# A change to a kernel

A Trainium2 kernel in raw Bass. Each change is traced through the code before it is run; then its result is given, and at the end why.

## The inputs

From the reference program:

~~~python
kernel_name = 'mk_adj_resnorm_d2_adj_r2_696db3'
~~~

The reference program's inputs, by name, type and shape:

~~~text
x: float32 [128, 128, 256]
adj: float32 [128, 128]
L0_gnn_weight: float32 [256, 256]
L0_gnn_bias: float32 [256]
L1_gnn_w3_w: float32 [256, 512]
L1_gnn_w3_b: float32 [256]
L1_gnn_u3_w: float32 [256, 256]
L1_gnn_u3_b: float32 [256]
L1_gnn_w4_w: float32 [256, 512]
L1_gnn_w4_b: float32 [256]
L1_gnn_w5_w: float32 [256, 512]
L1_gnn_w5_b: float32 [256]
L1_gnn_u5_w: float32 [256, 256]
L1_gnn_u5_b: float32 [256]
~~~

## The kernel

This version passes the check below. Parts that the changes do not touch are left out, as marked.

~~~python
from contextlib import ExitStack
import concourse.bass as bass
from concourse import mybir
F32 = mybir.dt.float32
F32R = mybir.dt.float32r
ALU = mybir.AluOpType
ACT = mybir.ActivationFunctionType
P = 128
G = 4
C = 2
Q = 32
BLOCKS = P // Q
STEPS = 3
EPS = 1e-5
def gnn_kernel(nc, x, adj_t, w0, b0, w3_t, w4_t, w5_t, u3_t, u5_t, biases, out):
    B, N, D = x.shape
    assert N == P and D == C * P and B % G == 0
    GROUPS = B // G
    COLS = G * N
    WIDE = C * COLS
    RUN = G * Q
    MOVED = 16 * BLOCKS
    X_RING = 4
    H_RING = 8
    NAT_RING = 8
    FOUR = 4
    ROUND = FOUR * STEPS
    SLOTS = GROUPS * STEPS
    LAST = GROUPS - 1
    def at(s):
        return FOUR * (s // ROUND) + s % FOUR, s % ROUND // FOUR
    def slot_of(g, t):
        return ROUND * (g // FOUR) + FOUR * t + g % FOUR
# ... lines 34 to 39 stand in the diff
    SUM = {g: PRODUCT[g] + 1 for g in LATER}
    MEASURE = {g: PRODUCT[g] + 2 for g in LATER}
    NORM = {g: PRODUCT[g] + 3 for g in LATER}
    BLOCKS_AT = {g: 6 if g == FOUR else NORM[g] for g in LATER}
    def group_at(s, stage, behind=0):
        for g in LATER:
            if stage[g] + behind == s:
                return g
        return None
    def turned_in_a_blocks(g):
# ... lines 50 to 55 stand in the diff
        return [g for g in range(LAST) if output_slot(g) + (offset if g < LATE else last_offset) == s]
    def early_output_at(s, offset):
        return [g for g in output_at(s, offset) if g < LATE]
    SUM_UP = 1
    MEAN, SPREAD, RESULT, STORE = 3, 4, 4, 5
    LAST_RESULT, LAST_STORE = 2, 3
    LATE = GROUPS - FOUR
    END = output_slot(LAST) + LAST_STORE
    MOVES = []
    for s in range(END + 1):
# ... lines 66 to 68 left out
    nth_move = {step: m for m, step in enumerate(MOVES)}
    x_groups = x.rearrange("(n b) m d -> n m b d", b=G)
    out_groups = out.rearrange("(n b) m d -> n m b d", b=G)
    with ExitStack() as ctx:
        def sb(name, shape, dt=F32):
            return ctx.enter_context(nc.sbuf_tensor(name, shape, dt))
        def sem(name):
            return ctx.enter_context(nc.semaphore(name))
        def some(n, make, name, *args):
            return [make(f"{name}_{'abcdefgh'[i]}", *args) for i in range(n)]
        def scratch(name):
# ... lines 80 to 86 stand in the diff
        minus_half, minus_one, eps = sb("minus_half", [P, G]), sb("minus_one", [P, G]), sb("eps", [P, G])
        w0_raw = sb("w0_raw", [P, C, D])
        w0_hi, w0_lo = sb("w0_hi", [P, C, D], F32R), sb("w0_lo", [P, C, D], F32R)
        NAMES = ("w4", "u3", "w5", "w3", "u5")
        gate_hi = {n: sb(f"{n}_hi", [P, C, D], F32R) for n in NAMES}
        gate_lo = {n: sb(f"{n}_lo", [P, C, D], F32R) for n in NAMES}
        x_in = some(X_RING, sb, "x_in", [P, G, D])
        ax_hi, ax_lo = sb("ax_hi", [P, C, COLS], F32R), sb("ax_lo", [P, C, COLS], F32R)
        h0_nat = some(NAT_RING, sb, "h0_nat", [P, BLOCKS, C, RUN])
        h0_blocks = sb("h0_blocks", [P, BLOCKS, C * RUN])
        h_t = some(H_RING, sb, "h_t", [P, BLOCKS, C, RUN])
        h_hi, h_lo = sb("h_hi", [P, C, COLS], F32R), sb("h_lo", [P, C, COLS], F32R)
        h_blocks = some(2, sb, "h_blocks", [P, BLOCKS, C * RUN])
        h_landed = some(2, sb, "h_landed", [P, BLOCKS, C, RUN])
        nat_hi, nat_lo = sb("nat_hi", [P, C, COLS], F32R), sb("nat_lo", [P, C, COLS], F32R)
        a_blocks, a_landed = sb("a_blocks", [P, BLOCKS, C, RUN]), sb("a_landed", [P, BLOCKS, C, RUN])
        a_hi, a_lo = some(2, sb, "a_hi", [P, C, COLS], F32R), some(2, sb, "a_lo", [P, C, COLS], F32R)
        rh = sb("rh", [P, C, COLS])
        rh_hi, rh_lo = sb("rh_hi", [P, C, COLS], F32R), sb("rh_lo", [P, C, COLS], F32R)
        z_sb, hv = sb("z_sb", [P, C, COLS]), sb("hv", [P, C, COLS])
        result = some(2, sb, "result", [P, G, D])
        def as_weights(buffer):
            return buffer[:, :, :].rearrange("p b (k o) -> p (b k) o", o=D)
# ... lines 110 to 112 left out
        def norm_buffers(name):
            return (sb(name + "_sums", [P, G, 6]), sb(name + "_meanvar", [P, G, 2]),
                    sb(name + "_var_eps_sb", [P, G]), sb(name + "_rstd_sb", [P, G]),
                    sb(name + "_mean_rstd", [P, G]), sb(name + "_shift", [P, G]))
        h0_norm, out_norm = norm_buffers("h0"), norm_buffers("out")
        def pass_buffers(name):
            return sb(name + "_total", [P, G]), sb(name + "_neg_mean", [P, G]), sb(name + "_spread", [P, G])
        x_pass, out_pass = pass_buffers("x"), pass_buffers("out")
        to_neg_mean, sixteen = sb("to_neg_mean", [P, G]), sb("sixteen", [P, G])
        h0_scratch, x_scratch = scratch("h0_scratch"), scratch("x_scratch")
        h_scratch, a_scratch = some(2, scratch, "h_scratch"), some(2, scratch, "a_scratch")
        def bank_pair(name):
            return ctx.enter_context(nc.psum_tensor(name, [P, C, COLS], F32))
        ps_r, ps_h, ps_a, ps_l = bank_pair("ps_r"), bank_pair("ps_h"), bank_pair("ps_a"), bank_pair("ps_l")
        first_state = {g: h_t[(g + 2) % H_RING] for g in (LAST - 1, LAST)}
        last_sum = a_blocks[:, :, :, :].rearrange("p j c x -> p (j c x)").rearrange("p (c x) -> p c x", c=C)
        last_result = x_in[LAST % X_RING]
# ... lines 130 to 133 left out
        def by_node(ps):
            return ps[:, :, :].rearrange("p c (b d) -> p (c b) d", d=D)
        def flat(tensor):
            return tensor[:, :, :].rearrange("p c x -> p (c x)")
        def flat_blocks(tensor):
            return tensor[:, :, :, :].rearrange("p j c x -> p (j c x)")
        def by_batch_and_chunk(tensor):
            return tensor[:, :, :].rearrange("p c (r n) -> p (c r) n", n=N)
        def in_batches(h0):
            return h0[:, :, :, :].rearrange("p i c x -> p (i c x)").rearrange("p (b d) -> p b d", d=D)
        def first_banks(g):
# ... lines 145 to 152 stand in the diff
            return tensor[:, :, :].rearrange("p c (j x) -> p c j x", j=BLOCKS)
        def result_rows(g):
            return h0_nat[g % NAT_RING] if g < LAST - 1 else h_landed[nth_move[g, STEPS - 1] % 2]
# ... lines 156 to 161 stand in the diff
        x_eps_added, x_rstd_ready, x_scaled = sem("x_eps_added"), sem("x_rstd_ready"), sem("x_scaled")
        out_summed, out_centred, out_spread_ready = sem("out_summed"), sem("out_centred"), sem("out_spread_ready")
        out_eps_added, out_rstd_ready, out_scaled = sem("out_eps_added"), sem("out_rstd_ready"), sem("out_scaled")
        half_biased = sem("half_biased")
        x_blocks_ready, x_written, x_moved = sem("x_blocks_ready"), sem("x_written"), sem("x_moved")
        xt_hi_ready, xt_lo_ready, xw_done = sem("xt_hi_ready"), sem("xt_lo_ready"), sem("xw_done")
        xw_hi_ready, xw_lo_ready = sem("xw_hi_ready"), sem("xw_lo_ready")
        x_loaded, out_stored = some(X_RING, sem, "x_loaded"), some(2, sem, "out_stored")
        h0_written, h0_moved = sem("h0_written"), sem("h0_moved")
        h0_again = {g: sem(f"h0_again_{g}") for g in (LAST - 1, LAST)}
# ... lines 172 to 175 left out
        w0_hi_ready, w0_ready = sem("w0_hi_ready"), sem("w0_ready")
# ... lines 177 to 180 left out
        ax_done, y_done, a_done = sem("ax_done"), sem("y_done"), sem("a_done")
        u_done, r_done, z_done, h_done = sem("u_done"), sem("r_done"), sem("z_done"), sem("h_done")
        ax_hi_ready, nat_hi_ready, h_hi_ready = sem("ax_hi_ready"), sem("nat_hi_ready"), sem("h_hi_ready")
# ... lines 184 to 186 left out
        ax_lo_ready, nat_lo_ready, h_lo_ready = sem("ax_lo_ready"), sem("nat_lo_ready"), sem("h_lo_ready")
# ... lines 188 to 199 left out
        x_biased = sem("x_biased")
# ... lines 201 to 205 left out
        def _(sp):
            def weights(w):
                return w.rearrange("(c p) o -> p c o", p=P)
            def load_gate(name, w):
                sp.dma_start(w_raw[name] if name in w_raw else u_raw[name], weights(w)).then_inc(gate_in[name], 16)
            def load(g):
                if g >= X_RING:
                    sp.wait_ge(h0_ready, g - X_RING + 1)
                sp.dma_start(x_in[g % X_RING][:, :, :], x_groups[g]).then_inc(x_loaded[g % X_RING], 16)
            def to_dram(dst, blocks, written):
                sp.dma_start(dst, blocks).then_inc(written, 16)
            def to_quadrants(landed, src, moved):
                by_target = src.rearrange("(i q) j e -> j q i e", q=Q)
                for to in range(BLOCKS):
                    sp.dma_start(landed[to * Q:(to + 1) * Q].rearrange("q i c x -> q i (c x)"),
                                 by_target[to]).then_inc(moved, 16)
            def write_a(s):
                n = s - FOUR
                half = n % 2
                sp.wait_ge(a_blocks_ready, n + 1)
                if n >= 2:
                    sp.wait_ge(a_moved[half], (n // 2) * MOVED)
                to_dram(a_scratch[half], a_blocks[:, :, :, :].rearrange("p j c x -> p j (c x)"), a_written[half])
            def read_a(s):
                n = s - FOUR
                half = n % 2
                sp.wait_ge(a_written[half], (n // 2 + 1) * 16)
                sp.wait_ge(a_lo_ready, s)
                to_quadrants(a_landed[:, :, :, :], a_scratch[half], a_moved[half])
            def write_h(m):
                half = m % 2
                sp.wait_ge(h_blocks_ready, m + 1)
                if m >= 2:
                    sp.wait_ge(h_moved[half], (m // 2) * MOVED)
                to_dram(h_scratch[half], h_blocks[half][:, :, :], h_written[half])
            def read_h(m):
                half = m % 2
                sp.wait_ge(h_written[half], (m // 2 + 1) * 16)
                if m >= 2:
                    g, t = MOVES[m - 2]
                    if t < STEPS - 1:
                        sp.wait_ge(nat_lo_ready, slot_of(g, t + 1) - FOUR + 1)
                    else:
                        sp.wait_ge(res_added, g + 1)
                to_quadrants(h_landed[half][:, :, :, :], h_scratch[half], h_moved[half])
            def write_h0(g):
                sp.wait_ge(h0_blocks_ready, g + 1)
                if g >= 1:
                    sp.wait_ge(h0_moved, g * MOVED)
                if g - 1 in h0_again:
                    sp.wait_ge(h0_again[g - 1], MOVED)
                to_dram(h0_scratch, h0_blocks[:, :, :], h0_written)
            def read_h0(g):
                sp.wait_ge(h0_written, (g + 1) * 16)
                if g >= H_RING:
                    sp.wait_ge(h_blocks_ready, nth_move[g - H_RING, STEPS - 1] + 1)
                to_quadrants(h_t[g % H_RING][:, :, :, :], h0_scratch, h0_moved)
            def read_h0_again(g):
                sp.wait_ge(h_blocks_ready, nth_move[g + 2 - H_RING, STEPS - 1] + 1)
                to_quadrants(first_state[g][:, :, :, :], h0_scratch, h0_again[g])
            def write_x(g):
                n = g - FOUR
                sp.wait_ge(x_blocks_ready, n + 1)
                if n >= 1:
                    sp.wait_ge(x_moved, n * MOVED)
                to_dram(x_scratch, flat_blocks(a_blocks).rearrange("p (i x) -> p i x", i=BLOCKS)
                        if turned_in_a_blocks(g) else h0_blocks[:, :, :], x_written)
            def read_x(g):
                sp.wait_ge(x_written, (g - FOUR + 1) * 16)
                if g >= H_RING:
                    sp.wait_ge(h_blocks_ready, nth_move[g - H_RING, STEPS - 1] + 1)
                to_quadrants(h_t[g % H_RING][:, :, :, :], x_scratch, x_moved)
            def store_last():
                for half, done in ((slice(0, G // 2), last_half), (slice(G // 2, G), last_out)):
                    sp.wait_ge(done, 1)
                    sp.dma_start(out_groups[LAST][:, half, :], last_result[:, half, :]).then_inc(last_stored, 16)
            def store(g):
                sp.wait_ge(out_ready, g + 1)
                sp.dma_start(out_groups[g], result[g % 2][:, :, :]).then_inc(out_stored[g % 2], 16)
# ... lines 285 to 291 stand in the diff
            load(3)
            load_gate("u3", u3_t)
            load_gate("w5", w5_t)
            load_gate("w3", w3_t)
            load_gate("u5", u5_t)
            sp.dma_start(bias_in[:, :, :], biases).then_inc(gate_bias_in, 16)
            write_h0(0)
            read_h0(0)
            load(4)
            load(5)
# ... lines 302 to 330 left out
            sp.wait_ge(out_stored[0], 16 * (GROUPS // 2))
            sp.wait_ge(out_stored[1], 16 * (GROUPS // 2 - 1))
            sp.wait_ge(last_stored, 32)
        @block.tensor
        def _(pe):
            def split_product(psum, name, hi, lo, start, stop, signal=None, wait=None, outputs=range(C)):
                w_hi, w_lo = gate_hi[name], gate_lo[name]
                for o in outputs:
                    for n, (w, v) in enumerate(((w_hi, hi), (w_lo, hi), (w_hi, lo))):
                        for c in range(C):
                            if wait is not None and o == 0:
                                wait(n, c)
                            mm = pe.matmul(psum[:, o, :], w[:, c, o * P:(o + 1) * P], v[:, c, :],
                                           start=start and n == 0 and c == 0, stop=stop and n == 2 and c == C - 1,
                                           skip_group_check=True)
                    if signal is not None:
# ... lines 347 to 363 stand in the diff
                                       adjt[:, :], start=True, stop=True)
# ... lines 365 to 375 stand in the diff
                mm.then_inc(y_done, 1)
            def first_product(g):
                pe.wait_ge(y_added, after(g - 1))
                pe.wait_ge(xt_lo_ready, g - FOUR + 1)
                hi, lo = by_batch_and_chunk(ax_hi), by_batch_and_chunk(ax_lo)
                for b in range(G):
                    for c in range(C):
                        for n, (v, w) in enumerate(((hi, w0_hi), (hi, w0_lo), (lo, w0_hi))):
                            mm = pe.matmul(by_node(ps_l)[:, b, :], v[:, b * C + c, :], w[:, c, :],
                                           start=n == 0 and c == 0, stop=n == 2 and c == C - 1,
                                           skip_group_check=True)
                mm.then_inc(xw_done, 1)
            def graph_of_product(g):
                pe.wait_ge(xw_lo_ready, g - FOUR + 1)
                for half in range(C):
                    for k, (w, v) in enumerate(((adj_hi, ax_hi), (adj_lo, ax_hi), (adj_hi, ax_lo))):
                        mm = pe.matmul(ps_l[:, half, :], w[:, :], v[:, half, :], start=k == 0, stop=k == 2,
                                       skip_group_check=True)
                mm.then_inc(y_done, 1)
            def graph_by_features(g):
                pe.wait_ge(h0_ready, g + 1)
                if g == 0:
                    pe.wait_ge(y_added, after(0))
# ... lines 399 to 401 left out
                for c in range(C):
                    for b in range(G):
                        mm = pe.matmul(ps_a[:, c, :].rearrange("p (j b e) -> p j b e", b=G, e=Q)[:, :, b, :],
# ... lines 405 to 407 left out
            def graph(s):
                n = s - FOUR
                if n < 0:
                    graph_by_features(s)
                    return
                pe.wait_ge(nat_hi_ready, n + 1)
                if n >= 1:
                    pe.wait_ge(a_blocks_ready, n)
                else:
                    pe.wait_ge(a_lo_ready, FOUR)
                for c in range(C):
                    for k, (w, v) in enumerate(((adj_hi, nat_hi), (adj_lo, nat_hi), (adj_hi, nat_lo))):
                        if c == 0 and k == 2:
                            pe.wait_ge(nat_lo_ready, n + 1)
                        mm = pe.matmul(ps_a[:, c, :], w[:, :], v[:, c, :], start=k == 0, stop=k == 2,
                                       skip_group_check=True)
                mm.then_inc(a_done, 1)
            def state_product(s):
# ... lines 426 to 430 left out
                if s == 0:
                    split_product(ps_r, "u3", h_hi, h_lo, False, True, r_done, h_parts)
                    return
                pe.wait_ge(z_ready, 2 * s)
                split_product(ps_r, "u3", h_hi, h_lo, True, False, None, h_parts, range(0, C - 1))
                split_product(ps_r, "u3", h_hi, h_lo, True, False, u_done, None, range(C - 1, C))
            def r_product(s):
# ... lines 438 to 443 left out
                if s == 0:
                    pe.wait_ge(gates_ready, 1)
                    split_product(ps_r, "w4", a_hi[half], a_lo[half], True, False, None, a_parts)
                else:
                    split_product(ps_r, "w4", a_hi[half], a_lo[half], False, True, r_done, a_parts)
            def candidate_product(s):
                half = s % 2
                if s == 0:
                    pe.wait_ge(gates_ready, 3)
                    pe.wait_ge(y_added, after(2))
                else:
                    pe.wait_ge(hv_ready, 2 * s)
                split_product(ps_h, "w5", a_hi[half], a_lo[half], True, False)
            def gates(s):
# ... lines 458 to 460 left out
                for o in range(C):
                    pe.wait_ge(r_ready, 2 * s + o + 1)
                    split_product(ps_r, "w3", a_hi[half], a_lo[half], False, True, z_done, None, range(o, o + 1))
                def rh_parts(k, c):
                    if k == 0:
                        pe.wait_ge(rh_hi_ready, 2 * s + c + 1)
                    if k == 2:
                        pe.wait_ge(rh_lo_ready, 2 * s + c + 1)
                if s == 0:
                    pe.wait_ge(gates_ready, 5)
                split_product(ps_h, "u5", rh_hi, rh_lo, False, True, h_done, rh_parts)
            def first_layer(s):
                if (g := group_at(s, PRODUCT)) is not None:
                    first_product(g)
# ... lines 475 to 493 stand in the diff
            pe.wait_ge(gates_ready, 2)
            state_product(0)
            graph(1)
            candidate_product(0)
            gates(0)
            for s in range(1, SLOTS):
                if s + 1 < SLOTS:
                    if s + 1 == FOUR:
                        pe.wait_ge(adj_ready, 1)
                    graph(s + 1)
# ... lines 504 to 506 left out
                candidate_product(s)
                gates(s)
            pe.wait_ge(ident_ready, 1)
            for c in range(C):
                pe.wait_ge(last_ready, c + 1)
                for b in range(G):
                    tr = pe.transpose(by_node(ps_l)[:, b, c * P:(c + 1) * P], last_sum[:, c, b * N:(b + 1) * N],
                                      ident[:, :])
            tr.then_inc(last_t_done, 1)
        @block.scalar
# ... lines 517 to 533 stand in the diff
                copy(by_batch_and_chunk(ax_hi).rearrange("p r (j e) -> p j r e", e=Q),
                     h_t[g % H_RING][:, :, :, :].rearrange("p j c (b e) -> p j (c b) e", e=Q)).then_inc(xt_hi_ready, 1)
            def product_high(g):
                act.wait_ge(xw_done, g - FOUR + 1)
                copy(flat(ax_hi), flat(ps_l)).then_inc(xw_hi_ready, 1)
            def result_batch(g, b):
                return result[g % 2][:, b, :].rearrange("p (c i f) -> p c i f", c=C, f=Q)
            def totals(rows, into, ready):
                for b in range(G):
                    total = act.activation(rows(b), rows(b), ACT.Identity, accum_out=into[:, b:b + 1])
                total.then_inc(ready, 1)
            def spreads(rows, squares, neg_mean, into, ready):
                for b in range(G):
                    spread = act.activation(squares(b), rows(b), ACT.Square, bias=neg_mean[:, b:b + 1],
                                            scale=1.0 / 16, accum_out=into[:, b:b + 1])
                spread.then_inc(ready, 1)
            def first_totals(g):
                act.wait_ge(y_added, after(g))
                totals(lambda b: x_in[g % X_RING][:, b, :], x_pass[0], x_summed)
            def first_spreads(g):
# ... lines 554 to 558 left out
                spreads(lambda b: x_in[g % X_RING][:, b, :], lambda b: in_batches(h0_nat[g % NAT_RING])[:, b, :], x_pass[1], x_pass[2], x_spread_ready)
# ... lines 560 to 567 left out
            def first_norm(g):
# ... lines 569 to 572 left out
                _, _, _, rstd, _, shift = h0_norm
                for b in range(G):
                    if g < FOUR:
                        nm = act.activation(in_batches(h0_nat[FOUR + g])[:, b, :], x_in[g % X_RING][:, b, :],
                                            ACT.Identity, bias=shift[:, b:b + 1], scale=rstd[:, b:b + 1])
                    else:
                        nm = act.activation(rows_of(h0_nat[g % NAT_RING], b),
                                            x_in[g % X_RING][:, b, :].rearrange("p (c i f) -> p c i f", c=C, f=Q),
# ... lines 581 to 583 left out
            def first_rows(g):
                act.wait_ge(h0_ready, g + 1)
                for b in range(G):
                    cp = copy(rows_of(h0_nat[g], b), in_batches(h0_nat[FOUR + g])[:, b, :].rearrange(
                        "p (c i f) -> p c i f", c=C, f=Q))
                cp.then_inc(rows_ready, 1)
            def result_norm(g):
# ... lines 591 to 593 left out
                _, _, _, rstd, _, shift = out_norm
# ... lines 595 to 599 left out
            def last_norm():
                act.wait_ge(last_shift, 1)
                _, _, _, rstd, _, shift = h0_norm
                for b in range(G // 2, G):
                    nm = act.activation(last_result[:, b, :], by_node(ps_l)[:, b, :],
                                        ACT.Identity, bias=shift[:, b:b + 1], scale=rstd[:, b:b + 1])
                nm.then_inc(last_out, 1)
            def node_high(s):
# ... lines 608 to 610 left out
                else:
                    act.wait_ge(y_done, after(FOUR - 1))
# ... lines 613 to 619 left out
                copy(flat(nat_hi), flat_blocks(src)).then_inc(nat_hi_ready, 1)
            def state_high(s):
# ... lines 622 to 624 left out
                elif s > 1:
# ... lines 626 to 630 left out
                copy(in_quadrants(h_hi), chunks_first(h_t[g % H_RING])).then_inc(h_hi_ready, 1)
            def graph_high(s):
# ... lines 633 to 635 left out
                if n < 0:
                    act.wait_ge(a_done, s + 1)
                    copy(a_hi[half][:, :, :], ps_a[:, :, :]).then_inc(a_hi_ready, 1)
                else:
                    act.wait_ge(a_moved[n % 2], (n // 2 + 1) * MOVED)
                    copy(in_quadrants(a_hi[half]), chunks_first(a_landed)).then_inc(a_hi_ready, 1)
            def gate_high(name):
                copy(gate_hi[name][:, :, :], gate_raw[name]).then_inc(gates_hi_ready, 1)
            def reset_gate(s):
                for c in range(C):
                    act.wait_ge(r_done, 2 * s + c + 1)
                    act.activation(rh[:, c, :], ps_r[:, c, :], ACT.Sigmoid, bias=bias_r[:, c:c + 1]).then_inc(r_ready, 1)
            def reset_high(s):
                for c in range(C):
                    act.wait_ge(rh_ready, 2 * s + c + 1)
                    copy(rh_hi[:, c, :], rh[:, c, :]).then_inc(rh_hi_ready, 1)
            def update_gate(s):
                if s >= 1:
                    act.wait_ge(h_ready, s)
                for c in range(C):
                    act.wait_ge(z_done, 2 * s + c + 1)
                    act.activation(z_sb[:, c, :], ps_r[:, c, :], ACT.Sigmoid, bias=bias_z[:, c:c + 1]).then_inc(z_ready, 1)
            def candidate(s, c):
# ... lines 659 to 669 stand in the diff
            act.wait_ge(gate_sum["w4"], 1)
            gate_high("w4")
            act.wait_ge(gate_in["u3"], 16)
            gate_high("u3")
            act.wait_ge(adj_in, 16)
            copy(adj_hi[:, :], adjt[:, :]).then_inc(adj_hi_ready, 1)
            graph_high(0)
            first_graph_high(3)
            state_high(0)
            first_norm(1)
# ... lines 680 to 734 left out
        def _(dve):
            def low_part(dst, full, hi):
                return dve.tensor_tensor(dst, full, hi.bitcast(F32), ALU.subtract)
            def statistics(norm, rows, measured, aggregated, g, consumed, batches=range(G)):
                sums, meanvar = norm[0], norm[1]
                for b in batches:
                    st = dve.bn_stats(sums[:, b, :], rows(b))
                st.then_inc(measured, 1)
                if g >= 1:
                    dve.wait_ge(consumed, g)
                dve.wait_ge(measured, g + 1)
# ... lines 746 to 773 stand in the diff
                earlier = [k for k in LATER if k < g and turned_in_a_blocks(k) == turned_in_a_blocks(g)]
                if earlier:
                    dve.wait_ge(x_written, (earlier[-1] - FOUR + 1) * 16)
                if not turned_in_a_blocks(g):
                    dve.wait_ge(h0_written, 16 * (FOUR + len([k for k in LATER if BLOCKS_AT[k] < TURN[g]])))
                dve.transpose(into.rearrange("p (i r e) -> p r i e", i=BLOCKS, e=Q),
                              x_in[g % X_RING][:, :, :].rearrange("p b (c i f) -> p (b c) i f", c=C, f=Q)
                              ).then_inc(x_blocks_ready, 1)
            def turned_low(g):
                dve.wait_ge(xt_hi_ready, g - FOUR + 1)
                parts = (by_batch_and_chunk(t).rearrange("p r (j e) -> p j r e", e=Q) for t in (ax_lo, ax_hi))
                lo, hi = parts
                low_part(lo, h_t[g % H_RING][:, :, :, :].rearrange("p j c (b e) -> p j (c b) e", e=Q),
                         hi).then_inc(xt_lo_ready, 1)
            def product_low(g):
                dve.wait_ge(xw_hi_ready, g - FOUR + 1)
                low_part(flat(ax_lo), flat(ps_l), flat(ax_hi)).then_inc(xw_lo_ready, 1)
            def first_sum(g):
                rows = x_in[g % X_RING]
                dve.wait_ge(y_done, after(g))
                dve.wait_ge(x_biased, g + 1)
                dve.tensor_tensor(rows[:, :, :], by_node(first_banks(g)), rows[:, :, :], ALU.add).then_inc(y_added, 1)
                if g < FOUR:
                    dve.wait_ge(y_added, after(g))
# ... lines 798 to 814 left out
            def residual(g):
# ... lines 816 to 820 left out
                if g < LAST - 1:
                    dve.tensor_tensor(rows[:, :, :, :], rows[:, :, :, :], h_landed[m % 2][:, :, :, :],
                                      ALU.add).then_inc(res_added, 1)
# ... lines 824 to 836 left out
            def graph_blocks(s):
# ... lines 838 to 843 left out
                tr = dve.transpose(flat_blocks(a_blocks).rearrange("p (x e) -> p x e", e=Q),
                                   flat(ps_a).rearrange("p (x f) -> p x f", f=Q))
                tr.then_inc(a_blocks_ready, 1)
            def node_low(s):
# ... lines 848 to 850 left out
                low_part(flat(nat_lo), flat_blocks(src), flat(nat_hi)).then_inc(nat_lo_ready, 1)
            def state_low(s):
                dve.wait_ge(h_hi_ready, s + 1)
                low_part(in_quadrants(h_lo), chunks_first(h_t[at(s)[0] % H_RING]),
                         in_quadrants(h_hi)).then_inc(h_lo_ready, 1)
            def graph_low(s):
                half = s % 2
                dve.wait_ge(a_hi_ready, s + 1)
                if s < FOUR:
                    low_part(a_lo[half][:, :, :], ps_a[:, :, :], a_hi[half][:, :, :]).then_inc(a_lo_ready, 1)
                else:
                    low_part(in_quadrants(a_lo[half]), chunks_first(a_landed),
                             in_quadrants(a_hi[half])).then_inc(a_lo_ready, 1)
            def reset(s):
# ... lines 865 to 869 left out
                for c in range(C):
                    dve.wait_ge(rh_hi_ready, 2 * s + c + 1)
                    low_part(rh_lo[:, c, :], rh[:, c, :], rh_hi[:, c, :]).then_inc(rh_lo_ready, 1)
            def update(s):
# ... lines 874 to 880 left out
                if at(s) == (LAST - 1, STEPS - 1):
                    dve.wait_ge(with_first, 1)
                    dve.tensor_tensor(state, in_quadrants(hv), chunks_first(first_state[LAST - 1]),
                                      ALU.add).then_inc(h_ready, 1)
                else:
                    dve.tensor_tensor(state, in_quadrants(hv), state, ALU.add).then_inc(h_ready, 1)
# ... lines 887 to 905 left out
            def last_update():
# ... lines 907 to 914 left out
                dve.tensor_tensor(batches_first(0), quadrants_first(hv, 0),
                                  first_state[LAST][:, :, 0, :].rearrange("p j (b e) -> p j b e", e=Q),
                                  ALU.add).then_inc(last_ready, 1)
# ... lines 918 to 920 left out
                dve.tensor_tensor(batches_first(1), quadrants_first(hv, 1), quadrants_first(rh, 1),
                                  ALU.add).then_inc(last_ready, 1)
            def last_statistics():
                sums, meanvar, _, rstd, _, _ = h0_norm
                dve.wait_ge(last_t_done, 1)
                for b in range(G):
                    st = dve.bn_stats(sums[:, b, :], by_node(ps_l)[:, b, :])
                st.then_inc(last_stats, 1)
                dve.wait_ge(last_stats, 1)
                for b in range(G):
                    mv = dve.bn_aggr(meanvar[:, b, :], sums[:, b, :])
                mv.then_inc(last_var, 1)
                dve.wait_ge(last_var, 1)
                dve.wait_ge(last_rstd, 1)
                for b in range(G // 2):
                    nm = dve.tensor_scalar(last_result[:, b, :], by_node(ps_l)[:, b, :], meanvar[:, b, 0:1],
                                           rstd[:, b:b + 1], ALU.subtract, ALU.mult)
                nm.then_inc(last_half, 1)
# ... lines 939 to 955 stand in the diff
            gate_low("w5")
            gate_low("w3")
            gate_low("u5")
            dve.wait_ge(gate_bias_in, 16)
            dve.tensor_tensor(bias_z[:, :], bias_in[:, 0, :], bias_in[:, 3, :], ALU.add)
            dve.tensor_tensor(bias_r[:, :], bias_in[:, 1, :], bias_in[:, 3, :], ALU.add)
            dve.tensor_tensor(bias_h[:, :], bias_in[:, 2, :], bias_in[:, 4, :], ALU.add).then_inc(biases_ready, 1)
            first_blocks(1)
            for s in range(END + 1):
                if FOUR <= s + 1 < SLOTS:
# ... lines 966 to 968 left out
                elif 1 <= s < SLOTS:
# ... lines 970 to 978 left out
                if s == 0:
                    graph_low(1)
                    first_sum(3)
                    state_low(1)
                elif s + 1 < SLOTS:
                    state_low(s + 1)
                    graph_low(s + 1)
                if s in (0, 1):
                    first_blocks(s + 2)
                if s == 1:
                    dve.wait_ge(adj_hi_ready, 1)
                    low_part(adj_lo[:, :], adjt[:, :], adj_hi[:, :]).then_inc(adj_ready, 1)
# ... lines 991 to 1000 left out
                for g in output_at(s, SUM_UP):
                    residual(g)
                if s == SLOTS - 1:
                    last_prepare()
                if s == SLOTS:
                    last_statistics()
        @block.gpsimd
        def _(pool):
            pool.memset(ident[:, :], 0.0).then_inc(idle_ready, 1)
            pool.memset(minus_half[:, :], -0.5)
# ... lines 1011 to 1022 stand in the diff
                rows = x_in[g % X_RING]
                pool.wait_ge(x_blocks_ready, g - FOUR + 1)
                for half, (produced, done) in enumerate(((a_done, s + 2), (h_ready, s))):
                    pool.wait_ge(produced, done)
                    b = slice(half * G // 2, (half + 1) * G // 2)
                    add = pool.tensor_tensor(rows[:, b, :], rows[:, b, :],
                                             bias_row[:, :].unsqueeze(1).to_broadcast([P, G // 2, D]), ALU.add)
                    add.then_inc(half_biased if half == 0 else x_biased, 1)
            def centre(buffers, n, summed, centred):
                total, neg_mean, _ = buffers
                pool.wait_ge(summed, n + 1)
                pool.tensor_tensor(neg_mean[:, :], total[:, :], to_neg_mean[:, :], ALU.mult).then_inc(centred, 1)
            def scale_of_passes(norm, buffers, n, spread_ready, eps_added, rstd_ready, scaled, shift_ready):
                _, _, var_eps, rstd, mean_rstd, shift = norm
                _, neg_mean, spread = buffers
                pool.wait_ge(spread_ready, n + 1)
                pool.tensor_tensor(var_eps[:, :], spread[:, :], eps[:, :], ALU.add).then_inc(eps_added, 1)
# ... lines 1040 to 1045 left out
            def scale_and_shift(norm, g, var_ready, eps_added, rstd_ready, mean_ready, shift_ready, used, earlier):
                _, meanvar, var_eps, rstd, mean_rstd, shift = norm
# ... lines 1048 to 1050 left out
                pool.tensor_tensor(var_eps[:, :], meanvar[:, :, 1], eps[:, :], ALU.add).then_inc(eps_added, 1)
# ... lines 1052 to 1056 left out
                pool.tensor_tensor(shift[:, :], mean_rstd[:, :], minus_one[:, :], ALU.mult).then_inc(shift_ready, 1)
            def first_scale(g):
                scale_and_shift(h0_norm, g, h0_var, h0_var_eps, h0_rstd, h0_mean, h0_shift, h0_ready, g)
            def add_first_state(g):
                pool.wait_ge(h_ready, slot_of(g, STEPS - 2) + 1)
                pool.wait_ge(h0_again[g], MOVED)
                pool.tensor_tensor(first_state[g][:, :, :, :], first_state[g][:, :, :, :], h_t[g % H_RING][:, :, :, :],
                                   ALU.add).then_inc(with_first, 1)
            def add_halves(name):
                pool.wait_ge(gate_in[name], 16)
# ... lines 1067 to 1074 stand in the diff
            first_scale(1)
            add_bias(3)
            add_halves("w3")
            pool.wait_ge(gate_sum["w4"], 1)
            pool.wait_ge(gate_sum["w3"], 1)
            pool.tensor_tensor(gate_raw["w3"], gate_raw["w3"], gate_raw["w4"], ALU.subtract).then_inc(gate_sum["w3"], 1)
            first_scale(2)
            first_scale(3)
            pool.wait_ge(ax_done, 1)
            pool.affine_select(out=ident[:, :], in_=ident[:, :], compare_op=ALU.not_equal, fill=1.0, base=0,
# ... lines 1085 to 1105 left out
def kernel(x, adj, L0_gnn_weight, L0_gnn_bias, L1_gnn_w3_w, L1_gnn_w3_b, L1_gnn_u3_w, L1_gnn_u3_b, L1_gnn_w4_w,
# ... lines 1107 to 1113 left out
    arrays = {
# ... lines 1115 to 1117 left out
        "b0": np.ascontiguousarray(L0_gnn_bias).reshape(1, -1),
# ... lines 1119 to 1131 left out
~~~

## The check

Each version is built for the chip and then run in the instruction-level simulator with its race detector on. The run must end, and the outputs must be finite and agree with the reference within bounds. A version can fail by a data race, a semaphore race, a deadlock, NaN or inf, wrong values, a read of memory that it has not written, or a refusal by the build. The simulator fills memory that was never written with NaN and refuses most reads of bytes that still belong to an earlier tile.

## Change 1, to the kernel above

~~~diff
--- before.py
+++ after.py
@@ -34,6 +34,7 @@
     def output_slot(g):
         return slot_of(g, STEPS - 1) + 1 + (0 if g >= GROUPS - FOUR else 2 * (g % FOUR))
     LATER = range(FOUR, GROUPS)
+    WHOLE, HALVES = (slice(0, COLS),), (slice(0, COLS // 2), slice(COLS // 2, COLS))
     FIRST_PRODUCTS = {FOUR: 2, FOUR + 1: 4, FOUR + 2: 6}
     TURN = {g: g - FOUR if g < FOUR + 2 else STEPS * g - 16 for g in LATER}
     PRODUCT = {g: FIRST_PRODUCTS[g] if g in FIRST_PRODUCTS else STEPS * g - 12 for g in LATER}
@@ -50,6 +51,10 @@
         return g < FOUR + 2
     def after(g):
         return g + 2
+    def summed(g):
+        return g + G
+    def split(g):
+        return G if g == 0 else g + G + 1
     def output_at(s, offset):
         return [g for g in range(LAST) if output_slot(g) + offset == s]
     def result_at(s, offset, last_offset):
@@ -80,7 +85,7 @@
             return nc.dram_tensor(name, [P, BLOCKS, C * RUN], F32, kind="Internal").ap()
         adjt = sb("adjt", [P, N])
         adj_hi, adj_lo = sb("adj_hi", [P, N], F32R), sb("adj_lo", [P, N], F32R)
-        bias_row = sb("bias_row", [P, D])
+        bias_row, bias_one, ones = sb("bias_row", [P, D]), sb("bias_one", [1, D]), sb("ones", [1, P])
         bias_in = sb("bias_in", [P, 5, C])
         bias_z, bias_r, bias_h = sb("bias_z", [P, C]), sb("bias_r", [P, C]), sb("bias_h", [P, C])
         ident = sb("ident", [P, P])
@@ -145,8 +150,8 @@
             return (ps_a, ps_l, ps_h, ps_l)[g] if g < FOUR else ps_l
         def first_parts(g):
             return (nat_hi, nat_lo) if g in (1, 3) else (ax_hi, ax_lo)
-        def halves_of(banks):
-            return banks[:, :, :].rearrange("p h (c x) -> p h c x", c=C)
+        def batch_bank(b):
+            return (ps_h, ps_r)[b // C][:, b % C, 0:C * N].rearrange("p (c n) -> p c n", c=C)
         def chunks_first(tensor):
             return tensor[:, :, :, :].rearrange("p j c x -> p c j x")
         def in_quadrants(tensor):
@@ -156,6 +161,7 @@
         def rows_of(tensor, b):
             return tensor[:, :, :, b * Q:(b + 1) * Q].rearrange("p i c f -> p c i f")
         adj_in, w0_in, bias_in_s, gate_bias_in = sem("adj_in"), sem("w0_in"), sem("bias_in_s"), sem("gate_bias_in")
+        bias_spread, bias_ready, ones_ready = sem("bias_spread"), sem("bias_ready"), sem("ones_ready")
         gate_in = {n: sem(n + "_in") for n in NAMES}
         x_half = sem("x_half")
         x_summed, x_centred, x_spread_ready = sem("x_summed"), sem("x_centred"), sem("x_spread_ready")
@@ -285,7 +291,6 @@
             sp.dma_start(x_in[0][:, 0:G // 2, :], x_groups[0][:, 0:G // 2, :]).then_inc(x_half, 16)
             sp.dma_start(w0_raw[:, :, :], weights(w0)).then_inc(w0_in, 16)
             sp.dma_start(x_in[0][:, G // 2:G, :], x_groups[0][:, G // 2:G, :]).then_inc(x_loaded[0], 16)
-            sp.dma_start(bias_row[:, :], b0.to_broadcast([P, D])).then_inc(bias_in_s, 16)
             load(1)
             load(2)
             load_gate("w4", w4_t)
@@ -347,17 +352,18 @@
                         mm.then_inc(signal, 1)
             def first_graph(g, batches=range(G)):
                 banks = first_banks(g)
-                if (g, 0) == (0, batches[0]):
+                if g == 0 and batches[-1] < G // 2:
                     pe.wait_ge(x_half, 16)
                 else:
                     pe.wait_ge(x_loaded[g % X_RING], (g // X_RING + 1) * 16)
+                if g == 1:
+                    pe.wait_ge(bias_ready, 1)
                 if g == FOUR - 1:
                     pe.wait_ge(y_added, after(1))
                 for c in range(C):
                     for b in batches:
                         if g == 0:
-                            half, b2 = divmod(b, G // 2)
-                            into = halves_of(banks)[:, half, c, b2 * N:(b2 + 1) * N]
+                            into = batch_bank(b)[:, c, :]
                         else:
                             into = banks[:, c, b * N:(b + 1) * N]
                         mm = pe.matmul(into, x_in[g % X_RING][:, b, c * P:(c + 1) * P],
@@ -365,11 +371,20 @@
                 mm.then_inc(ax_done, 1)
             def first_weights(g, batches=range(G)):
                 banks, (hi, lo) = first_banks(g), first_parts(g)
-                pe.wait_ge(ax_lo_ready, after(g) if batches[-1] == G - 1 else 1)
                 for b in batches:
+                    if g == 0:
+                        pe.wait_ge(ax_lo_ready, b + 1)
+                    elif g == 1 and b in (0, G // 2):
+                        pe.wait_ge(ax_lo_ready, split(0) + 1 + b // (G // 2))
+                    elif b == 0:
+                        pe.wait_ge(ax_lo_ready, split(g))
                     for c in range(C):
                         cols = slice(b * N, (b + 1) * N)
-                        for n, (v, w) in enumerate(((hi, w0_hi), (hi, w0_lo), (lo, w0_hi))):
+                        if g == 0 and c == 0 and b == 0:
+                            pe.wait_ge(w0_hi_ready, 1)
+                        for n, (v, w) in enumerate(((hi, w0_hi), (lo, w0_hi), (hi, w0_lo))):
+                            if g == 0 and c == 0 and b == 0 and n == 2:
+                                pe.wait_ge(w0_ready, 1)
                             mm = pe.matmul(by_node(banks)[:, b, :], v[:, c, cols], w[:, c, :],
                                            start=n == 0 and c == 0, stop=n == 2 and c == C - 1,
                                            skip_group_check=True)
@@ -475,19 +490,21 @@
                 if (g := group_at(s, SUM)) is not None:
                     graph_of_product(g)
             pe.wait_ge(idle_ready, 1)
-            for _ in range(10):
-                pe.matmul(ps_r[:, 0, 0:P], ident[:, :], ident[:, :], start=True, stop=True)
+            for _ in range(7):
+                pe.matmul(ps_a[:, 0, 0:P], ident[:, :], ident[:, :], start=True, stop=True)
             pe.wait_ge(adj_in, 16)
-            first_graph(0, range(G // 2))
-            first_graph(0, range(G // 2, G))
-            pe.wait_ge(w0_ready, 1)
+            for b in range(G):
+                first_graph(0, range(b, b + 1))
+            pe.wait_ge(bias_in_s, 16)
+            pe.wait_ge(ones_ready, 1)
+            pe.matmul(ps_l[:, 0, 0:D], ones[:, :], bias_one[:, :], start=True, stop=True).then_inc(bias_spread, 1)
             first_weights(0, range(G // 2))
             first_weights(0, range(G // 2, G))
             first_graph(1)
             first_graph(2)
             first_weights(1)
+            graph(0)
             first_weights(2)
-            graph(0)
             first_graph(3)
             r_product(0)
             first_weights(3)
@@ -517,17 +534,19 @@
         def _(act):
             def copy(dst, src):
                 return act.activation(dst, src, ACT.Copy)
-            def first_half_high():
-                act.wait_ge(ax_done, 1)
-                copy(ax_hi[:, :, 0:COLS // 2], halves_of(ps_a)[:, 0]).then_inc(ax_hi_ready, 1)
-                act.wait_ge(ax_done, 2)
-                copy(ax_hi[:, :, COLS // 2:COLS], halves_of(ps_a)[:, 1]).then_inc(ax_hi_ready, 1)
+            def first_batch_high(b):
+                act.wait_ge(ax_done, b + 1)
+                copy(ax_hi[:, :, b * N:(b + 1) * N], batch_bank(b)).then_inc(ax_hi_ready, 1)
             def first_graph_high(g):
                 hi, _ = first_parts(g)
-                act.wait_ge(ax_done, after(g))
+                act.wait_ge(ax_done, summed(g))
                 if g >= 2:
                     act.wait_ge(y_done, after(g - 2))
-                copy(hi[:, :, :], first_banks(g)[:, :, :]).then_inc(ax_hi_ready, 1)
+                for cols in (HALVES if g == 1 else WHOLE):
+                    copy(hi[:, :, cols], first_banks(g)[:, :, cols]).then_inc(ax_hi_ready, 1)
+            def bias_rows():
+                act.wait_ge(bias_spread, 1)
+                copy(bias_row[:, :], ps_l[:, 0, 0:D]).then_inc(bias_ready, 1)
             def turned_high(g):
                 act.wait_ge(y_done, after(g - 1))
                 act.wait_ge(x_moved, (g - FOUR + 1) * MOVED)
@@ -659,11 +678,15 @@
                 act.wait_ge(h_done, 2 * s + c + 1)
                 act.activation(hv[:, c, :], ps_h[:, c, :], ACT.Tanh, bias=bias_h[:, c:c + 1]).then_inc(hv_ready, 1)
             act.dma_start(adjt[:, :], adj_t).then_inc(adj_in, 16)
+            act.dma_start(bias_one[:, :], b0).then_inc(bias_in_s, 16)
             act.wait_ge(idle_ready, 1)
             act.activation(hv[:, 0, 0:1], ident[:, 0:1], ACT.Sigmoid)
+            first_batch_high(0)
             act.wait_ge(w0_in, 16)
             copy(w0_hi[:, :, :], w0_raw[:, :, :]).then_inc(w0_hi_ready, 1)
-            first_half_high()
+            for b in range(1, G):
+                first_batch_high(b)
+            bias_rows()
             first_graph_high(1)
             first_graph_high(2)
             first_norm(0)
@@ -746,28 +769,30 @@
                 for b in range(G):
                     mv = dve.bn_aggr(meanvar[:, b, :], sums[:, b, :])
                 mv.then_inc(aggregated, 1)
-            def first_half_low():
-                for n, cols in enumerate((slice(0, COLS // 2), slice(COLS // 2, COLS))):
-                    dve.wait_ge(ax_hi_ready, n + 1)
-                    low_part(ax_lo[:, :, cols], halves_of(ps_a)[:, n], ax_hi[:, :, cols]).then_inc(ax_lo_ready, 1)
+            def first_batch_low(b):
+                cols = slice(b * N, (b + 1) * N)
+                dve.wait_ge(ax_hi_ready, b + 1)
+                low_part(ax_lo[:, :, cols], batch_bank(b), ax_hi[:, :, cols]).then_inc(ax_lo_ready, 1)
             def first_half_sum():
                 rows, half = x_in[0], G // 2
                 dve.wait_ge(y_done, 1)
-                dve.wait_ge(x_biased, 1)
+                dve.wait_ge(half_biased, 1)
                 dve.tensor_tensor(rows[:, 0:half, :], by_node(ps_a)[:, 0:half, :], rows[:, 0:half, :],
                                   ALU.add).then_inc(y_added, 1)
                 dve.wait_ge(y_added, 1)
                 for b in range(half):
                     dve.bn_stats(h0_norm[0][:, b, :], rows[:, b, :])
                 dve.wait_ge(y_done, 2)
+                dve.wait_ge(x_biased, 1)
                 dve.tensor_tensor(rows[:, half:G, :], by_node(ps_a)[:, half:G, :], rows[:, half:G, :],
                                   ALU.add).then_inc(y_added, 1)
                 dve.wait_ge(y_added, 2)
                 statistics(h0_norm, lambda b: rows[:, b, :], h0_stats, h0_var, 0, h0_shift, range(half, G))
             def first_graph_low(g):
                 hi, lo = first_parts(g)
-                dve.wait_ge(ax_hi_ready, after(g))
-                low_part(lo[:, :, :], first_banks(g)[:, :, :], hi[:, :, :]).then_inc(ax_lo_ready, 1)
+                for n, cols in enumerate(HALVES if g == 1 else WHOLE):
+                    dve.wait_ge(ax_hi_ready, split(0) + 1 + n if g == 1 else split(g))
+                    low_part(lo[:, :, cols], first_banks(g)[:, :, cols], hi[:, :, cols]).then_inc(ax_lo_ready, 1)
             def turn(g):
                 dve.wait_ge(x_loaded[g % X_RING], (g // X_RING + 1) * 16)
                 into = flat_blocks(a_blocks) if turned_in_a_blocks(g) else h0_blocks[:, :, :].rearrange("p i x -> p (i x)")
@@ -939,17 +964,19 @@
             def gate_low(name):
                 dve.wait_ge(gates_hi_ready, NAMES.index(name) + 1)
                 low_part(gate_lo[name][:, :, :], gate_raw[name], gate_hi[name][:, :, :]).then_inc(gates_ready, 1)
+            first_batch_low(0)
             dve.wait_ge(w0_hi_ready, 1)
             low_part(w0_lo[:, :, :], w0_raw[:, :, :], w0_hi[:, :, :]).then_inc(w0_ready, 1)
-            first_half_low()
+            for b in range(1, G):
+                first_batch_low(b)
             first_half_sum()
             first_graph_low(1)
             first_graph_low(2)
             first_blocks(0)
             gate_low("w4")
             first_sum(1)
+            graph_low(0)
             gate_low("u3")
-            graph_low(0)
             first_graph_low(3)
             state_low(0)
             first_sum(2)
@@ -1011,12 +1038,18 @@
             pool.memset(minus_one[:, :], -1.0)
             pool.memset(to_neg_mean[:, :], -1.0 / (16 * D))
             pool.memset(sixteen[:, :], 16.0)
+            pool.memset(ones[:, :], 1.0).then_inc(ones_ready, 1)
             pool.memset(eps[:, :], EPS).then_inc(norm_constants, 1)
             pool.wait_ge(norm_constants, 1)
             def add_bias(g):
-                pool.wait_ge(ax_done, after(g))
+                pool.wait_ge(ax_done, summed(g))
                 if g == 0:
-                    pool.wait_ge(bias_in_s, 16)
+                    pool.wait_ge(bias_ready, 1)
+                    for half, done in ((slice(0, G // 2), half_biased), (slice(G // 2, G), x_biased)):
+                        pool.tensor_tensor(x_in[0][:, half, :], x_in[0][:, half, :],
+                                           bias_row[:, :].unsqueeze(1).to_broadcast([P, G // 2, D]),
+                                           ALU.add).then_inc(done, 1)
+                    return
                 pool.tensor_tensor(x_in[g % X_RING][:, :, :], x_in[g % X_RING][:, :, :],
                                    bias_row[:, :].unsqueeze(1).to_broadcast([P, G, D]), ALU.add).then_inc(x_biased, 1)
             def add_bias_in_halves(g, s):
@@ -1067,8 +1100,8 @@
                 w = w_raw[name]
                 pool.tensor_tensor(w[:, 0:C, :], w[:, 0:C, :], w[:, C:2 * C, :], ALU.add).then_inc(gate_sum[name], 1)
             add_bias(0)
+            first_scale(0)
             add_halves("w4")
-            first_scale(0)
             add_bias(1)
             add_bias(2)
             add_halves("w5")
~~~

### Trace

1. The hunks, in diff order.
 - Constants: `WHOLE` and `HALVES` column slices are added.
 - `summed(g)` and `split(g)` give new thresholds for `ax_done`, `ax_hi_ready` and `ax_lo_ready`.
 - SBUF: `bias_one` [1, D] and `ones` [1, P] are added.
 - `halves_of` becomes `batch_bank(b)`, which uses banks of `ps_h` and `ps_r`.
 - Semaphores `bias_spread`, `bias_ready` and `ones_ready` are added.
 - SP: the broadcast DMA of `bias_row` goes.
 - PE `first_graph`: one batch per call for g=0, and a `bias_ready` wait for g=1.
 - PE `first_weights`: per-batch waits, and a new order of the three terms.
 - PE prologue: warm-up moves to `ps_a`, a bias matmul writes `ps_l`, and `graph(0)` moves up.
 - ACT: `first_batch_high`, `first_graph_high` in halves for g=1, `bias_rows`, and a DMA of `bias_one`.
 - DVE: `first_batch_low`, a changed `first_half_sum`, `first_graph_low` in halves for g=1, and `graph_low(0)` earlier.
 - Pool: memset of `ones`, `add_bias(0)` in two halves, `first_scale(0)` earlier.

2. Counts on `ax_done`. The four calls `first_graph(0, range(b, b + 1))` give 1 to 4, then g=1 gives 5, g=2 gives 6 and g=3 gives 7. `summed(g)` = g+4 gives 4, 5, 6, 7, which agrees. Pool's `pool.wait_ge(ax_done, 1)` before rewriting `ident` still follows the warm-up matmuls in PE order, so it holds.

3. Counts on `ax_hi_ready` and `ax_lo_ready`. The four batches give 1 to 4, the two halves of g=1 give 5 and 6, g=2 gives 7, g=3 gives 8. `split(0)` = 4, `split(2)` = 7, `split(3)` = 8. For g=1 the low half n waits for 5+n. `first_weights(1)` waits for 5 at b=0 and 6 at b=2. As counts, all agree.

4. Batch banks of g=0. b=0 and 1 use `ps_h` banks 0 and 1, and b=2 and 3 use `ps_r` banks 0 and 1, columns 0:256 each, split into two chunks of 128. Can PE write a bank that ACT or DVE still reads? Each batch has its own bank, and `first_weights(0)` writes `ps_a`. `first_graph(2)` next writes `ps_h`, and `r_product(0)` writes `ps_r`; PE has by then passed `pe.wait_ge(ax_lo_ready, b + 1)` at b=3, meaning 4, so every low part, and every high copy it waited for, is done. Closed.

5. Input halves: b=0 and 1 satisfy `batches[-1] < G // 2` and wait for `x_half`; b=2 and 3 wait for `x_loaded[0]`. Both loads cover the batches read.

6. Bias path. `bias_one` is filled by the ACT DMA and awaited by `pe.wait_ge(bias_in_s, 16)`; `ones` is filled by Pool and awaited through `ones_ready`. The matmul has K=1, 128 output partitions and 256 fp32 columns, inside one 2 KiB bank. ACT copies `ps_l[:, 0, 0:D]` after `bias_spread`, and PE's next `ps_l` write, `first_graph(1)`, waits for `bias_ready`. Pool reads `bias_row` after `bias_ready`. This closes.

7. Weights of g=0. The first use of `w0_hi` follows `w0_hi_ready`, and `w0_lo` at n=2 follows `w0_ready`. Start is still at n=0, c=0 and stop at n=2, c=1, so the sum is unchanged. `y_done` rises once per pair of batches; b=0 and 1 fill `ps_a` bank 0 and b=2 and 3 bank 1, so DVE reads bank 0 while PE writes bank 1.

8. Deadlock in the prologue. ACT needs `ax_done`, `w0_in` and `bias_spread`. PE supplies `ax_done` and `bias_spread` before it waits on `ax_lo_ready`. Pool's `add_bias(0)` needs `ax_done` 4 and `bias_ready`, DVE needs `half_biased` 1 and `x_biased` 1, and `first_scale(0)` needs the DVE statistics that follow from these. No printed edge runs backwards. `half_biased` now gets an extra increment from g=0; no other printed line waits on it.

9. Halves of g=1. Does the earlier start of `first_weights(1)` overwrite a product that is still being split? The source is `first_banks(1)`, which is `ps_l`. `first_graph(1)` writes `banks[:, c, b*N:(b+1)*N]`, so bank c=0 holds batches 0 to 3 of chunk 0, in columns 0:128, 128:256, 256:384 and 384:512, and bank c=1 holds chunk 1 likewise. Each entry of `HALVES` therefore spans both banks: half 1 is `ps_l[:, 0, 256:512]` and `ps_l[:, 1, 256:512]`.

10. The destination of `first_weights(1)` is `by_node(banks)[:, b, :]`, again on `ps_l`. With `"p c (b d) -> p (c b) d"` and d=256, b=0 is bank 0 columns 0:256 and b=1 is bank 0 columns 256:512. At b=0 PE waits for `split(0) + 1 + 0` = 5, which is only the low part of half 0. At b=1 neither branch of the wait chain applies, as b is not in `(0, G // 2)`, so there is no wait. The wait for 6 comes at b=2, after both writes.

11. DVE, after raising 5, waits for `ax_hi_ready` 6 and reads `first_banks(g)[:, :, 256:512]`, bank 0 columns 256:512 included. ACT's second copy reads the same columns and need not be finished at 5 either. Does anything else order these reads before PE? Between `first_graph(1)` and `first_weights(1)` PE runs only `first_graph(2)`, whose printed waits are on `x_loaded`, not on 6. So nothing orders PE's b=1 write against the second half's reads of the same bytes. PE's b=0 write shares bank 0, on all partitions, with those reads too; the Trainium skill's PSUM page makes any TensorE write concurrent with another engine's access in one bank and quadrant a collision, disjoint columns included. The removed `after(g)` wait covered the whole low part before any write. This stays open as a fault.

12. Remaining places. g=2 and g=3 keep `WHOLE` and wait for 7 and 8 at b=0, so their overwrites follow the complete read. `graph(0)` into `ps_a` waits for `h0_ready` 1 and `y_added` 2, so the `ps_a` reads of `first_half_sum` are finished. The earlier `graph_low(0)` needs ACT's `graph_high(0)`, whose printed ACT predecessors are `gate_high("w4")` and `gate_high("u3")`; neither waits on DVE's later `gate_low("u3")` in a printed line.

13. The fault of steps 10 and 11 is met at `first_weights(1)` early in the prologue, and its missing ordering does not depend on timing. Wrong values for group 1 could follow, but the race detector should meet the unordered `ps_l` accesses first. The forecast is a data race with a PSUM bank conflict.

Verdict before the run: it fails with a data race (chance of passing: 4 in 100).

### Result

The version failed with a data race.

~~~text
PsumBankConflict: PSUM bank conflict (core 0): DVE READ(ps_l) and the earlier Activation READ(ps_l) both use PSUM bank 6, partitions 0-31, and nothing orders them: the earlier instruction is Activation instruction #11 and engine DVE is only synchronized with Activation instructions through #10.
Prior Instruction I-11304 : ACT Activation out=[dt.float32r@nat_hi_set+256:[[1024, 128], [512, 2], [1, 256]]] in=[dt.float32@ps_l_set+256:[[1024, 128], [512, 2], [1, 256]], 0, 1, 0] func=ActivationFunctionType.Copy  update:S[ax_hi_ready]++1
Current Instruction I-14947 : DVE TensorTensor wait:S[ax_hi_ready]>=5 out=[dt.float32r@nat_lo_set:[[1024, 128], [512, 2], [1, 256]]] in=[dt.float32@ps_l_set:[[1024, 128], [512, 2], [1, 256]], dt.float32@nat_hi_set:[[1024, 128], [512, 2], [1, 256]]] op=AluOpType.subtract  update:S[ax_lo_ready]++1
~~~

## Trying a fix

Steps 9 to 11 saw that each entry of HALVES spans both ps_l banks, but named only PE's write as the collision. The message shows two reads. Activation #11 is the second copy, from ps_l+256, and sets ax_hi_ready to 6; DVE's first `low_part` waits only for 5, which the first copy, #10, supplies. Counting two banks each for ps_r, ps_h, ps_a and ps_l, bank 6 is ps_l's bank 0. The change's HALVES loop in `first_graph_high` set this off. A repair must put each half in its own bank. Laying group 1 out by batch pair when `first_graph` writes it does that, and also cures step 11's early overwrite: products of batches 0 and 1 then land where only the first half stood.

~~~diff
--- before.py
+++ after.py
@@ -151,4 +151,8 @@
         def first_parts(g):
             return (nat_hi, nat_lo) if g in (1, 3) else (ax_hi, ax_lo)
+        def halves_of(banks):
+            return banks[:, :, :].rearrange("p h (c x) -> p h c x", c=C)
+        def first_source(g, n):
+            return halves_of(first_banks(g))[:, n] if g == 1 else first_banks(g)[:, :, :]
         def batch_bank(b):
             return (ps_h, ps_r)[b // C][:, b % C, 0:C * N].rearrange("p (c n) -> p c n", c=C)
@@ -365,4 +369,7 @@
                         if g == 0:
                             into = batch_bank(b)[:, c, :]
+                        elif g == 1:
+                            half, b2 = divmod(b, G // 2)
+                            into = halves_of(banks)[:, half, c, b2 * N:(b2 + 1) * N]
                         else:
                             into = banks[:, c, b * N:(b + 1) * N]
@@ -543,6 +550,6 @@
                 if g >= 2:
                     act.wait_ge(y_done, after(g - 2))
-                for cols in (HALVES if g == 1 else WHOLE):
-                    copy(hi[:, :, cols], first_banks(g)[:, :, cols]).then_inc(ax_hi_ready, 1)
+                for n, cols in enumerate(HALVES if g == 1 else WHOLE):
+                    copy(hi[:, :, cols], first_source(g, n)).then_inc(ax_hi_ready, 1)
             def bias_rows():
                 act.wait_ge(bias_spread, 1)
@@ -793,5 +800,5 @@
                 for n, cols in enumerate(HALVES if g == 1 else WHOLE):
                     dve.wait_ge(ax_hi_ready, split(0) + 1 + n if g == 1 else split(g))
-                    low_part(lo[:, :, cols], first_banks(g)[:, :, cols], hi[:, :, cols]).then_inc(ax_lo_ready, 1)
+                    low_part(lo[:, :, cols], first_source(g, n), hi[:, :, cols]).then_inc(ax_lo_ready, 1)
             def turn(g):
                 dve.wait_ge(x_loaded[g % X_RING], (g // X_RING + 1) * 16)
~~~

ACT's second copy now reads bank 7 while DVE reads bank 6. PE rewrites bank 6 after ax_lo_ready 5 and bank 7 after 6, so each write follows both reads of its bank. Counts, storage and the layout of nat_hi and nat_lo stay the same. The remaining risk is a fault hidden behind this one, such as an unseen wait on half_biased or another moved prologue step. A pass is likely. Chance of passing: 82 in 100.

The patched version passed the check.

The run confirms that the reported conflict is gone and that no other fault shows in the simulator; the patched version was not run on a chip. The patch cures the fault by giving each half its own bank. The try's "must" is too strong: waits that put both ACT copies before DVE's first `low_part`, and both low parts before PE's b=0 write, would also order these accesses, though that was not run. It adds no wait, and keeps both the overlap of ACT with DVE and the early start of `first_weights(1)`. The hunks were tested only together, so none is proven alone.

## Why change 1 failed

The rule is bank and quadrant, reads against reads included; it rests on the message and the Trainium skill's PSUM page. Disjoint columns do not help. Before the change, group 1 had one copy and one `low_part`, and `dve.wait_ge(ax_hi_ready, after(g))` put all of ACT's reads before DVE's.

A chip would be harmed if the reads overlap, which nothing in the failing code prevents: that page measured ScalarE-read with VectorE-read on one bank and quadrant raising `PSUM_COLLISION`, with wrong data read.

The trace in hindsight. Step 9 decided it: each `HALVES` entry "spans both banks". Steps 10 and 11 then followed a different pair, PE's b=0 and b=1 writes against half 1's reads. That pair is unordered in the failing code too, but it is not the one reported; ACT read against DVE read was never named, though both readers stood in step 11.

Step 12 is false in "whose printed ACT predecessors are `gate_high("w4")` and `gate_high("u3")`": `copy(adj_hi[:, :], adjt[:, :])`, `first_norm(0)` and others are also printed before `graph_high(0)`.

The patched version lacks the PE fault: b=0 and b=1 write half 0's bank after 5, and b=2 and b=3 write the other after the wait for 6. It keeps `graph(0)` and `graph_low(0)` early, so its pass also settles step 12's deadlock question in the simulator.

To carry over. When a PSUM copy is split so that one engine starts on part one while another is still on part two, list the banks each slice touches; where nothing orders the two engines, disjoint columns in a shared bank and quadrant still conflict, two reads included.
